# Deeper key/query gather ring, shorter value-load ring, and the second feed-forward bias folded into its matmul as an extra contraction row

A Trainium2 kernel in raw Bass, reviewed for correctness before it was run.

## The reference

~~~python
import numpy as np
import jax
import jax.numpy as jnp
def _softmax(x, axis=-1):
    return jax.nn.softmax(x, axis=axis)
def _gelu(x):
    return jax.nn.gelu(x, approximate=True)
def _silu(x):
    return jax.nn.silu(x)
def _sigmoid(x):
    return jax.nn.sigmoid(x)
def _layernorm(x, axis=-1, eps=1e-05):
    m = jnp.mean(x, axis=axis, keepdims=True)
    v = jnp.var(x, axis=axis, keepdims=True)
    return (x - m) / jnp.sqrt(v + eps)
def _scatter_add(tgt, idx, src, axis=0):
    return tgt.at[idx].add(src)
def _segment_sum(src, seg, n):
    return jax.ops.segment_sum(src, seg, n)
kernel_name = 'mk_gnn_resnorm_d2_gnn_r32_39a6f3'
def setup_inputs(seed: int=0):
    np.random.seed(seed)
    _w = jnp.asarray
    def _rec_inputs():
        import jax
        import jax.numpy as jnp
        _gk = jax.random.key(seed)
        x = -7.329e-05 + 0.9999 * jax.random.normal(jax.random.fold_in(_gk, 1), (10000, 512), jnp.float32)
        _s = jax.random.randint(jax.random.fold_in(_gk, 2), (2500,), 0, 10000, jnp.int32)
        _d = jax.random.randint(jax.random.fold_in(_gk, 3), (2500,), 0, 10000, jnp.int32)
        _loop = jnp.arange(10000, dtype=jnp.int32)
        src = jnp.concatenate([_s, _d, _loop])
        dst = jnp.concatenate([_d, _s, _loop])
        _o = jnp.argsort(dst, stable=True)
        src = src[_o]
        dst = dst[_o]
        return (x, src, dst)
    x, src, dst = _rec_inputs()
    def _L0_gnn_setup():
        import jax, jax.numpy as jnp
        import numpy as np
        N_NODES = 3125
        N_EDGES = 25600
        D = 512
        L = 3
        LN_EPS = 1e-05
        key = jax.random.key(seed)
        ks = jax.random.split(key, 8)
        x = jax.random.normal(ks[0], (N_NODES, D), dtype=jnp.float32)
        edge_index = jax.random.randint(ks[1], (2, N_EDGES), 0, N_NODES, dtype=jnp.int32)
        scale = 1.0 / np.sqrt(D)
        W_l = jax.random.normal(ks[2], (L, D, D), dtype=jnp.float32) * scale
        W_r = jax.random.normal(ks[3], (L, D, D), dtype=jnp.float32) * scale
        b = jax.random.normal(ks[4], (L, D), dtype=jnp.float32) * 0.01
        ln_g = jnp.ones((L, D), dtype=jnp.float32)
        ln_b = jnp.zeros((L, D), dtype=jnp.float32)
        return {'x': x, 'edge_index': edge_index, 'W_l': W_l, 'W_r': W_r, 'b': b, 'ln_g': ln_g, 'ln_b': ln_b}
    _L0_gnn_all = _L0_gnn_setup()
    _L0_gnn_in = {k: v for k, v in _L0_gnn_all.items() if k in ('W_l', 'W_r', 'b', 'ln_g', 'ln_b')}
    del _L0_gnn_all
    def _L1_gnn_setup():
        import jax, jax.numpy as jnp
        import numpy as np
        N, E, DM, H, DFF = (625, 20000, 512, 8, 64)
        DK = DM // H
        def _layernorm(x, g, b, eps=1e-05):
            mu = jnp.mean(x, axis=-1, keepdims=True)
            var = jnp.mean(jnp.square(x - mu), axis=-1, keepdims=True)
            return (x - mu) * jax.lax.rsqrt(var + eps) * g + b
        key = jax.random.key(seed)
        ks = jax.random.split(key, 12)
        s = 0.02
        h = jax.random.normal(ks[0], (N, DM), dtype=jnp.float32)
        src = jax.random.randint(ks[1], (E,), 0, N, dtype=jnp.int32)
        dst = jnp.sort(jax.random.randint(ks[2], (E,), 0, N, dtype=jnp.int32))
        return {'h': h, 'src': src, 'dst': dst, 'Wq': jax.random.normal(ks[3], (DM, DM), dtype=jnp.float32) * s, 'Wk': jax.random.normal(ks[4], (DM, DM), dtype=jnp.float32) * s, 'Wv': jax.random.normal(ks[5], (DM, DM), dtype=jnp.float32) * s, 'Wo': jax.random.normal(ks[6], (DM, DM), dtype=jnp.float32) * s, 'ln1_g': jnp.ones((DM,), jnp.float32), 'ln1_b': jnp.zeros((DM,), jnp.float32), 'ln2_g': jnp.ones((DM,), jnp.float32), 'ln2_b': jnp.zeros((DM,), jnp.float32), 'W1': jax.random.normal(ks[7], (DM, DFF), dtype=jnp.float32) * s, 'b1': jnp.zeros((DFF,), jnp.float32), 'W2': jax.random.normal(ks[8], (DFF, DM), dtype=jnp.float32) * s, 'b2': jnp.zeros((DM,), jnp.float32)}
    _L1_gnn_all = _L1_gnn_setup()
    _L1_gnn_in = {k: v for k, v in _L1_gnn_all.items() if k in ('Wq', 'Wk', 'Wv', 'Wo', 'ln1_g', 'ln1_b', 'ln2_g', 'ln2_b', 'W1', 'b1', 'W2', 'b2')}
    del _L1_gnn_all
    return {'x': x, 'src': src, 'dst': dst, 'L0_gnn_W_l': _L0_gnn_in['W_l'], 'L0_gnn_W_r': _L0_gnn_in['W_r'], 'L0_gnn_b': _L0_gnn_in['b'], 'L0_gnn_ln_g': _L0_gnn_in['ln_g'], 'L0_gnn_ln_b': _L0_gnn_in['ln_b'], 'L1_gnn_Wq': _L1_gnn_in['Wq'], 'L1_gnn_Wk': _L1_gnn_in['Wk'], 'L1_gnn_Wv': _L1_gnn_in['Wv'], 'L1_gnn_Wo': _L1_gnn_in['Wo'], 'L1_gnn_ln1_g': _L1_gnn_in['ln1_g'], 'L1_gnn_ln1_b': _L1_gnn_in['ln1_b'], 'L1_gnn_ln2_g': _L1_gnn_in['ln2_g'], 'L1_gnn_ln2_b': _L1_gnn_in['ln2_b'], 'L1_gnn_W1': _L1_gnn_in['W1'], 'L1_gnn_b1': _L1_gnn_in['b1'], 'L1_gnn_W2': _L1_gnn_in['W2'], 'L1_gnn_b2': _L1_gnn_in['b2']}
def reference(x, src, dst, L0_gnn_W_l, L0_gnn_W_r, L0_gnn_b, L0_gnn_ln_g, L0_gnn_ln_b, L1_gnn_Wq, L1_gnn_Wk, L1_gnn_Wv, L1_gnn_Wo, L1_gnn_ln1_g, L1_gnn_ln1_b, L1_gnn_ln2_g, L1_gnn_ln2_b, L1_gnn_W1, L1_gnn_b1, L1_gnn_W2, L1_gnn_b2):
    import jax
    import jax.numpy as jnp
    def _L0_gnn_ref(x, edge_index, W_l, W_r, b, ln_g, ln_b):
        import jax, jax.numpy as jnp
        import numpy as np
        N_NODES = 3125
        N_EDGES = 25600
        D = 512
        L = 3
        LN_EPS = 1e-05
        src = edge_index[0]
        tgt = edge_index[1]
        n = x.shape[0]
        cnt = jax.ops.segment_sum(jnp.ones((src.shape[0],), x.dtype), tgt, num_segments=n)
        inv_cnt = (1.0 / jnp.maximum(cnt, 1.0))[:, None]
        for i in range(W_l.shape[0]):
            x_in = x
            agg = jax.ops.segment_sum(x[src], tgt, num_segments=n) * inv_cnt
            h = agg @ W_l[i].T + x @ W_r[i].T + b[i]
            mu = jnp.mean(h, axis=-1, keepdims=True)
            var = jnp.mean(jnp.square(h - mu), axis=-1, keepdims=True)
            h = (h - mu) * jax.lax.rsqrt(var + LN_EPS) * ln_g[i] + ln_b[i]
            h = jax.nn.relu(h)
            x = h + x_in
        return x
    def _L1_gnn_ref(h, src, dst, Wq, Wk, Wv, Wo, ln1_g, ln1_b, ln2_g, ln2_b, W1, b1, W2, b2):
        import jax, jax.numpy as jnp
        import numpy as np
        N, E, DM, H, DFF = (625, 20000, 512, 8, 64)
        DK = DM // H
        def _layernorm(x, g, b, eps=1e-05):
            mu = jnp.mean(x, axis=-1, keepdims=True)
            var = jnp.mean(jnp.square(x - mu), axis=-1, keepdims=True)
            return (x - mu) * jax.lax.rsqrt(var + eps) * g + b
        n = h.shape[0]
        q = (h @ Wq).reshape(n, H, DK)
        k = (h @ Wk).reshape(n, H, DK)
        v = (h @ Wv).reshape(n, H, DK)
        e = jnp.einsum('ehd,ehd->eh', k[src], q[dst]) / np.sqrt(DK).astype(np.float32)
        m = jax.ops.segment_max(e, dst, num_segments=n)
        ex = jnp.exp(e - m[dst])
        z = jax.ops.segment_sum(ex, dst, num_segments=n)
        attn = ex / z[dst]
        a = jax.ops.segment_sum(attn[:, :, None] * v[src], dst, num_segments=n)
        a = a.reshape(n, DM)
        o = a @ Wo
        x = _layernorm(h + o, ln1_g, ln1_b)
        f = jax.nn.relu(x @ W1 + b1) @ W2 + b2
        return _layernorm(x + f, ln2_g, ln2_b)
    edge_index = jnp.stack([src, dst])
    x = _layernorm(x + _L0_gnn_ref(x, edge_index, L0_gnn_W_l, L0_gnn_W_r, L0_gnn_b, L0_gnn_ln_g, L0_gnn_ln_b), axis=-1)
    x = _layernorm(x + _L1_gnn_ref(x, src, dst, L1_gnn_Wq, L1_gnn_Wk, L1_gnn_Wv, L1_gnn_Wo, L1_gnn_ln1_g, L1_gnn_ln1_b, L1_gnn_ln2_g, L1_gnn_ln2_b, L1_gnn_W1, L1_gnn_b1, L1_gnn_W2, L1_gnn_b2), axis=-1)
    return x
_drawn_inputs = setup_inputs
def setup_inputs(seed=0):
    import zlib
    import numpy as np
    out = dict(_drawn_inputs(seed))
    spreads = {'L0_gnn_ln_g': (1.0, 0.2),
     'L0_gnn_ln_b': (0.0, 0.1),
     'L1_gnn_ln1_g': (1.0, 0.2),
     'L1_gnn_ln1_b': (0.0, 0.1),
     'L1_gnn_ln2_g': (1.0, 0.2),
     'L1_gnn_ln2_b': (0.0, 0.1),
     'L1_gnn_b1': (0.0, 0.8),
     'L1_gnn_b2': (0.0, 0.1)}
    factors = {'L0_gnn_b': 8.0, 'L1_gnn_Wq': 8.0, 'L1_gnn_Wk': 8.0}
    for name, (base, spread) in spreads.items():
        noise = np.random.default_rng([zlib.crc32(name.encode()), seed]).standard_normal(out[name].shape)
        drawn = base * np.exp(spread * noise) if base else spread * noise
        out[name] = jnp.asarray(drawn.astype(out[name].dtype))
    for name, factor in factors.items():
        out[name] = (out[name] * factor).astype(out[name].dtype)
    return out
~~~

## The kernel before

This version passed the check below.

Parts that the change does not touch are left out, as marked.

~~~python
import numpy as np
import concourse.bass as bass
from concourse import mybir
from contextlib import ExitStack
F32 = mybir.dt.float32
F32R = mybir.dt.float32r
I32 = mybir.dt.int32
ALU = mybir.AluOpType
ACT = mybir.ActivationFunctionType
AX = mybir.AxisListType
P = 128
D = 512
KC = D // P
NODES, EDGES = 10000, 15000
LAYERS, HEADS, DFF = 3, 8, 64
DK = D // HEADS
TS, CB = 8, 12
CS = 6
HS = 3
QS = 4
CU = CB // CS
TT = max(-(-NODES // (P * TS)), -(-EDGES // (P * CB)))
TILES, CHUNKS = TT * TS, TT * CB
NP, EP = TILES * P, CHUNKS * P
AW = D + HEADS
SKIP = 1 << 15
EPS = 1e-5
AHEAD = 3
FAR = 1.0e38
def in_turns(eng, units, stages):
    stages = [(stage, lag, rate[0] if rate else 1) for stage, lag, *rate in stages]
    late = max(-(-lag // (units * rate)) for _, lag, rate in stages)
# ... lines 33 to 49 left out
def build(nc, t, out):
    ctx = ExitStack()
    with ctx:
        def sem(name):
            return ctx.enter_context(nc.semaphore(name))
        def ring(name, n):
            return [sem(f"{name}{i}") for i in range(n)]
        def dram(name, shape, dt=F32):
            return nc.dram_tensor(name, shape, dt, kind="Internal").ap()
# ... lines 59 to 86 left out
        eps = sb("eps", [P, 1])
        ends_i = sb("ends_i", [CHUNKS, 4], I32)
        ends_f = sb("ends_f", [CHUNKS, 4])
        first_bc = sb("first_bc", [CHUNKS, CHUNKS], I32)
        last_bc = sb("last_bc", [CHUNKS, CHUNKS], I32)
        carry_m = sb("carry_m", [CHUNKS, CHUNKS])
        back_m = sb("back_m", [CHUNKS, CHUNKS])
        fixt = sb("fixt", [CHUNKS, 2])
        fix_i = sb("fix_i", [CHUNKS, 1], I32)
        ones_r = sb("ones_r", [P, P], F32R)
        onesf = sb("onesf", [P, P])
        drow = sb("drow", [CHUNKS, P], I32)
        e_all = sb("e_all", [P, CHUNKS, HEADS])
        shared = top[0]
        G = sb("G", [P, CS, D])
        Ghi = sb("Ghi", [P, HS, D], F32R)
        Glo = sb("Glo", [P, HS, D], F32R)
        E = sb("E", [P, HS, P], F32R)
        O = sb("O", [P, CS, AW])
        edges_end = top[0]
# ... lines 107 to 145 left out
        a_hi = sb("a_hi", [P, 2, D], F32R)
        a_lo = sb("a_lo", [P, 2, D], F32R)
        a_st = sb("a_st", [P, 2, 6])
        a_mv = sb("a_mv", [P, 2, 2])
        a_sd = sb("a_sd", [P, 2, 3])
        assert top[0] <= weights
        top[0] = shared
        b_k = sb("b_k", [P, QS, D])
        b_q = sb("b_q", [P, QS, D])
        v_h = sb("v_h", [P, TS, D])
        b_kq = sb("b_kq", [P, 2, D])
        v_hi = sb("v_hi", [P, 2, D], F32R)
        v_lo = sb("v_lo", [P, 2, D], F32R)
        v_o = sb("v_o", [P, 4, D])
        values_end = top[0]
        top[0] = weights + 4 * KC * D * 2
        m_e = sb("m_e", [CHUNKS, HEADS, P])
        m_f = sb("m_f", [CHUNKS, HEADS, P])
        m_new = sb("m_new", [CHUNKS, HEADS, P])
# ... lines 165 to 184 left out
        d_a = sb("d_a", [P, 4, AW])
        d_z = sb("d_z", [P, 4, 2, HEADS])
        d_h = sb("d_h", [P, 4, D])
        d_n = sb("d_n", [P, 2, D])
        d_hi = sb("d_hi", [P, 2, D], F32R)
        d_lo = sb("d_lo", [P, 2, D], F32R)
        d_s1 = sb("d_s1", [P, 2, D])
        d_y = sb("d_y", [P, TS, D])
        d_yt = sb("d_yt", [P, 2, D])
        d_f = sb("d_f", [DFF, 2, P])
        d_st = sb("d_st", [P, 6, 6])
        d_mv = sb("d_mv", [P, 6, 2])
        d_sd = sb("d_sd", [P, 6, 3])
        d_n2 = sb("d_n2", [P, 4, D])
        b2_hi = sb("b2_hi", [1, D], F32R)
        b2_lo = sb("b2_lo", [1, D], F32R)
        d_end = top[0]
        top[0] = weights + 4 * KC * D
        d_s2 = sb("d_s2", [P, 2, D])
        assert top[0] <= weights + 8 * KC * D
        top[0] = weights + 12 * KC * D
        d_s3 = sb("d_s3", [P, 2, D])
        w1 = sb("w1", [P, KC, DFF])
        w2 = sb("w2", [DFF, D])
        b1c = sb("b1c", [DFF, 1])
        b1s = sb("b1s", [DFF, 1])
        ln1_b = sb("ln1_b", [P, KC])
        assert top[0] <= weights + 16 * KC * D
        top[0] = weights + 20 * KC * D
        d_o = sb("d_o", [P, 4, D])
        assert top[0] <= weights + 24 * KC * D
        assert d_end <= weights, (d_end, weights)
        top[0] = rows_end
# ... lines 218 to 221 left out
        bank = [ctx.enter_context(nc.psum_tensor(f"bank{i}", [P, 512], F32)) for i in range(8)]
# ... lines 223 to 225 left out
        w_in, w_hi, w_lo = map(sem, ("w_in", "w_hi", "w_lo"))
        r_in = sem("r_in")
        gathered, scattered, lrow_out = ring("gathered", CS), ring("scattered", CS), ring("lrow_out", CS)
        z_in, z_out, zr_in = ring("z_in", 4), ring("z_out", 4), ring("zr_in", 4)
        b_in, z_tp, z_hi, z_lo, z_mm, z_ev, get2_set = map(
            sem, ("b_in", "z_tp", "z_hi", "z_lo", "z_mm", "z_ev", "get2_set"))
        get_set, put_set, hi_done, lo_done, eq_done, summed, out_main, out_extra = map(
            sem, ("get_set", "put_set", "hi_done", "lo_done", "eq_done", "summed", "out_main", "out_extra"))
        lr_in, carried, fix_in, fixed, fix_out = map(sem, ("lr_in", "carried", "fix_in", "fixed", "fix_out"))
        ring8, ring4, store4 = ring("ring8", 8), ring("ring4", 4), ring("store4", 4)
        xr_in = ring("xr_in", 4)
        inv_max, inv_done, an_done, tposed, nhi, nlo, mm_done, h_done = map(
            sem, ("inv_max", "inv_done", "an_done", "tposed", "nhi", "nlo", "mm_done", "h_done"))
        bn, ag, sd_done, rc, rs_done, nrm, g_mul, g_add, y_done = map(
            sem, ("bn", "ag", "sd_done", "rc", "rs_done", "nrm", "g_mul", "g_add", "y_done"))
        h_out, qk_out = ring("h_out", 4), ring("qk_out", 4)
        a_add, q_ev, k_ev = map(sem, ("a_add", "q_ev", "k_ev"))
        kq_in = ring("kq_in", QS)
        v_tp, v_hid, v_lod, v_mm, v_out, b_mul, b_red = map(sem, ("v_tp", "v_hid", "v_lod", "v_mm", "v_out", "b_mul", "b_red"))
        m_step, m_pe, m_act, ends_out, ends_in = map(sem, ("m_step", "m_pe", "m_act", "ends_out", "ends_in"))
        gx_done, ex_split, b2_split, b1_mm, b1_sum = map(sem, ("gx_done", "ex_split", "b2_split", "b1_mm", "b1_sum"))
        f_tp, f_t, f_1, f_r, f_2 = map(sem, ("f_tp", "f_t", "f_1", "f_r", "f_2"))
        s2_done, s3_done, o_done, nrm2, g_mul2, g_add2 = map(
            sem, ("s2_done", "s3_done", "o_done", "nrm2", "g_mul2", "g_add2"))
        ln2 = [sem(f"ln2_{n}") for n in ("bn", "ag", "sd", "rc", "rs")]
        ln3 = [sem(f"ln3_{n}") for n in ("bn", "ag", "sd", "rc", "rs")]
        ln1 = [bn, ag, sd_done, rc, rs_done]
        A0, D0 = LAYERS * TILES, (LAYERS + 1) * TILES
        XR_D = LAYERS * 2 * TT
        R4_A = LAYERS * 2 * TT * 16
        R4_D = R4_A + 2 * TT * 32
        ST_V, ST_D = LAYERS * 2 * TT, (LAYERS + 1) * 2 * TT
        def rows(i, s):
            return bass.ds((i * TS + s) * P, P)
        block = ctx.enter_context(nc.Block())
        @block.sync
        def _(eng):
# ... lines 263 to 286 left out
            for l in range(LAYERS):
# ... lines 288 to 309 left out
                def load(i, s):
                    g = (l * TT + i) * TS + s
                    wait(eng, an_done, g - 3)
                    eng.dma_start(ain[:, s % 4, :], agg[rows(i, s), :]).then_inc(ring4[s % 4], 16)
                def store(i, s):
                    g = (l * TT + i) * TS + s
                    eng.wait_ge(y_done, g + 1)
                    eng.dma_start(xs[rows(i, s), :], y[:, s % 4, :]).then_inc(store4[s % 4], 16)
                def load_x(i, s):
                    wait(eng, y_done, (l * TT + i) * TS + s - 3)
                    eng.dma_start(xin[:, s % 4, :], x_now[rows(i, s), :]).then_inc(xr_in[s % 4], 16)
                def load_z(i, s):
                    wait(eng, h_done, (l * TT + i) * TS + s - 3)
                    eng.dma_start(zin[:, s % 4, :], zs[rows(i, s), :]).then_inc(zr_in[s % 4], 16)
                in_turns(eng, TS, [(load, 0), (load_z, 5), (load_x, 8), (store, 12)])
            eng.wait_ge(w_lo, 2 * LAYERS + 2)
            load_weights(0, t["L1_gnn_Wv"])
            load_weights(1, t["L1_gnn_Wo"])
            def a_load(i, s):
                g = i * TS + s
                wait(eng, a_add, g - 3)
                eng.wait_ge(store4[s % 4], 16 * (2 * ((LAYERS - 1) * TT + i) + s // 4 + 1))
                eng.dma_start(a_x3[:, s % 4, :], xs[rows(i, s), :]).then_inc(ring4[s % 4], 16)
                eng.dma_start(a_x0[:, s % 4, :], t["x"][rows(i, s), :]).then_inc(ring4[s % 4], 16)
            def a_store_h(i, s):
                eng.wait_ge(nrm, A0 + i * TS + s + 1)
                eng.dma_start(hs[rows(i, s), :], a_h[:, s % 4, :]).then_inc(h_out[s % 4], 16)
            def a_store_qk(i, s):
                g = i * TS + s
                eng.wait_ge(q_ev, g + 1)
                eng.dma_start(qs[rows(i, s), :], a_q[:, s % 4, :]).then_inc(qk_out[s % 4], 16)
                eng.wait_ge(k_ev, g + 1)
                eng.dma_start(ks[rows(i, s), :], a_k[:, s % 4, :]).then_inc(qk_out[s % 4], 16)
            in_turns(eng, TS, [(a_load, 0), (a_store_h, 6), (a_store_qk, 11)])
            def v_load(i, s):
                wait(eng, v_tp, i * TS + s - 7)
                eng.wait_ge(h_out[s % 4], 16 * (2 * i + s // 4 + 1))
                eng.dma_start(v_h[:, s, :], hs[rows(i, s), :]).then_inc(ring8[s], 16)
            def v_store(i, s):
                eng.wait_ge(v_out, i * TS + s + 1)
                eng.dma_start(vs[rows(i, s), :], v_o[:, s % 4, :]).then_inc(store4[s % 4], 16)
            in_turns(eng, TS, [(v_load, 0), (v_store, 10)])
            eng.wait_ge(m_step, 14)
            eng.dma_start(ends_m, m_ce[:, :, :].rearrange("p a h -> p (a h)")).then_inc(ends_out, 16)
            eng.wait_ge(ends_out, 16)
            eng.dma_start(m_ends[:, :, :, :].rearrange("p c a h -> p (c a h)"),
                          ends_m.rearrange("c w -> (c w)").unsqueeze(0).broadcast_to([CHUNKS, 2 * CHUNKS * HEADS])
                          ).then_inc(ends_in, 16)
            for k, name in enumerate(("L1_gnn_ln1_g", "L1_gnn_ln1_b", "L1_gnn_ln2_g", "L1_gnn_ln2_b", "L1_gnn_b2")):
                eng.dma_start(rows_bc[:, k], t[name].broadcast_to([P, D])).then_inc(r_in, 16)
            in_turns(eng, CB, [(lambda i, s: save_last_row(3, i, s), 0)])
            carries(3)
            eng.dma_start(w1[:, :, :], t["L1_gnn_W1"].rearrange("(k p) n -> p k n", p=P)).then_inc(r_in, 16)
            eng.dma_start(w2[:, :], t["L1_gnn_W2"]).then_inc(r_in, 16)
            eng.dma_start(b1c[:, :], t["b1_col"]).then_inc(r_in, 16)
            eng.dma_start(ln1_b[:, :], t["ln1_b_cols"]).then_inc(r_in, 16)
            def d_load(i, s):
                g = i * TS + s
                wait(eng, an_done, A0 + g - 3)
                eng.dma_start(d_a[:, s % 4, :], agg[rows(i, s), :]).then_inc(ring4[s % 4], 16)
            def d_load_h(i, s):
                wait(eng, h_done, A0 + i * TS + s - 3)
                eng.dma_start(d_h[:, s % 4, :], hs[rows(i, s), :]).then_inc(xr_in[s % 4], 16)
            def d_load_again(i, s):
                wait(eng, s3_done, i * TS + s - 3)
                eng.dma_start(d_h2[:, s % 4, :], hs[rows(i, s), :]).then_inc(zr_in[s % 4], 16)
            def d_store(i, s):
                eng.wait_ge(o_done, i * TS + s + 1)
                eng.dma_start(out[rows(i, s), :], d_o[:, s % 4, :]).then_inc(store4[s % 4], 16)
            in_turns(eng, TS, [(d_load, 0), (d_load_h, 5), (d_load_again, 16), (d_store, 21)])
            for s in range(4):
                eng.wait_ge(store4[s], 16 * (ST_D + 2 * TT))
        @block.gpsimd
        def _(eng):
# ... lines 384 to 388 left out
            eng.affine_select(out=ident[:, :], in_=ident[:, :], compare_op=ALU.not_equal, fill=1.0,
                              base=0, pattern=[[-1, P]], channel_multiplier=1).then_inc(prep, 1)
            eng.memset(onesf[:, :], 1.0).then_inc(prep, 1)
            eng.wait_ge(tables, 7)
            eng.affine_select(out=carry_m[:, :], in_=carry_m[:, :], compare_op=ALU.is_gt, fill=0.0,
# ... lines 394 to 396 left out
            def aggregate(a, source):
# ... lines 398 to 435 left out
                eng.indirect_dma_start(
                    out=agg, out_offset=bass.IndirectOffsetOnAxis(ap=fix_i[:, 0:1], axis=0),
                    in_=fy[:, :], in_offset=None, bounds_check=last_row, oob_is_err=False).then_inc(fix_out, 16)
                eng.wait_ge(fix_out, 16 * (a + 1))
            for l in range(LAYERS):
                for s in range(4):
                    wait(eng, store4[s], 16 * 2 * TT * l)
                aggregate(l, t["x"] if l == 0 else xs)
                eng.wait_ge(r_in, 16 * 2 * (l + 1))
                def affine(i, s):
                    g = (l * TT + i) * TS + s
                    eng.wait_ge(nrm, g + 1)
                    eng.tensor_tensor(hn[:, s % 4, :], hn[:, s % 4, :], rows_bc[:, 1, :], ALU.mult).then_inc(g_mul, 1)
                    eng.wait_ge(g_mul, g + 1)
                    eng.tensor_tensor(hn[:, s % 4, :], hn[:, s % 4, :], rows_bc[:, 2, :], ALU.add).then_inc(g_add, 1)
                in_turns(eng, TS, [(affine, 0)])
            for s in range(4):
                eng.wait_ge(store4[s], 16 * 2 * TT * LAYERS)
            def a_sums(i, s):
                g = i * TS + s
                eng.wait_ge(ring4[s % 4], R4_A + 32 * (2 * i + s // 4 + 1))
                wait(eng, nrm, A0 + g - 3)
                eng.tensor_tensor(a_sum[:, s % 4, :], a_x3[:, s % 4, :], a_x0[:, s % 4, :], ALU.add).then_inc(a_add, 1)
            in_turns(eng, TS, [(a_sums, 0)])
            for s in range(4):
                eng.wait_ge(qk_out[s], 32 * 2 * TT)
            def gather_kq(i, s):
                g = i * CB + s
                wait(eng, b_mul, g - 3)
                if s % CS == 0:
                    eng.tensor_copy(get_now[:, s:s + CS], src_i[:, bass.ds(g, CS)]).then_inc(get_set, 1)
                    eng.tensor_copy(get_now2[:, s:s + CS], dst_i[:, bass.ds(g, CS)]).then_inc(get2_set, 1)
                    eng.wait_ge(get_set, (LAYERS * TT + i) * CU + s // CS + 1)
                    eng.wait_ge(get2_set, i * CU + s // CS + 1)
                eng.sem_inc(pool_go, 1)
                for tile, row, source in ((b_k, get_now, ks), (b_q, get_now2, qs)):
                    eng.indirect_dma_start(
                        out=tile[:, s % QS, :], out_offset=None, in_=source,
                        in_offset=bass.IndirectOffsetOnAxis(ap=row[:, s:s + 1], axis=0)).then_inc(kq_in[s % QS], 16)
            in_turns(eng, CB, [(gather_kq, 0)])
            for s in range(4):
                eng.wait_ge(store4[s], 16 * (ST_V + 2 * TT))
            eng.wait_ge(b_mul, CHUNKS)
            aggregate(3, vs)
            eng.wait_ge(r_in, 16 * (2 * LAYERS + 9))
            def attention(i, s):
                g = i * TS + s
# ... lines 483 to 488 left out
            def gain1(i, s):
                eng.wait_ge(nrm, D0 + i * TS + s + 1)
                eng.tensor_tensor(d_y[:, s, :], d_y[:, s, :], rows_bc[:, 0, :], ALU.mult).then_inc(g_mul, 1)
            def gain2(i, s):
                eng.wait_ge(nrm2, i * TS + s + 1)
                eng.tensor_tensor(d_n2[:, s % 4, :], d_n2[:, s % 4, :], rows_bc[:, 2, :], ALU.mult).then_inc(g_mul2, 1)
            def offset2(i, s):
                eng.wait_ge(g_mul2, i * TS + s + 1)
                eng.tensor_tensor(d_n2[:, s % 4, :], d_n2[:, s % 4, :], rows_bc[:, 3, :], ALU.add).then_inc(g_add2, 1)
            in_turns(eng, TS, [(gain1, 7), (gain2, 15), (attention, 1), (offset2, 15)])
        @block.tensor
        def _(eng):
            eng.wait_ge(prep, 3)
            def segment_sums(a, i, s):
                g = (a * TT + i) * CB + s
                o = s % 2
                eng.wait_ge(eq_done, g + 1)
                eng.wait_ge(hi_done, g + 1)
                wait(eng, out_main, g - 1)
                eng.matmul(bank[o][:, 0:D], E[:, s % HS, :], Ghi[:, s % HS, :], start=True, stop=False)
                eng.wait_ge(lo_done, g + 1)
                eng.matmul(bank[o][:, 0:D], E[:, s % HS, :], Glo[:, s % HS, :], start=False, stop=True)
                wait(eng, out_extra, g - 1)
                if a < 3:
                    last = eng.matmul(bank[2 + o][:, 0:HEADS], E[:, s % HS, :], ones_r[:, 0:HEADS], start=True, stop=True)
                else:
                    c = bass.ds(i * CB + s, 1)
                    eng.matmul(bank[2 + o][:, 0:HEADS], E[:, s % HS, :], ex_hi[:, c, :].rearrange("p c h -> p (c h)"), start=True, stop=False)
                    last = eng.matmul(bank[2 + o][:, 0:HEADS], E[:, s % HS, :], ex_lo[:, c, :].rearrange("p c h -> p (c h)"), start=False, stop=True)
                last.then_inc(summed, 1)
            def carry(a):
                eng.wait_ge(prep, 5)
                eng.wait_ge(out_main, CHUNKS * (a + 1))
                eng.wait_ge(out_extra, CHUNKS * (a + 1))
                eng.wait_ge(lr_in, 16 * (a + 1))
                eng.matmul(bank[0][0:CHUNKS, 0:D], carry_m[:, :], lr[:, 0:D], start=True, stop=True).then_inc(carried, 1)
                eng.matmul(bank[2][0:CHUNKS, 0:HEADS], carry_m[:, :], lr[:, D:AW], start=True, stop=True).then_inc(carried, 1)
                eng.wait_ge(fixed, 2 * (a + 1))
            def transpose4(into, tile):
# ... lines 528 to 583 left out
                wait(eng, k_ev, g - 1)
                product3(bank[4 + o][:, :], [(a_hi[:, o, :], a_lo[:, o, :], 1)]).then_inc(mm_done, 1)
            in_turns(eng, TS, [(a_transposes, 3), (a_products, 5)])
            eng.wait_ge(w_lo, 2 * LAYERS + 3)
            eng.wait_ge(k_ev, TILES)
            eng.wait_ge(q_ev, TILES)
            def v_transposes(i, s):
                g = i * TS + s
                wait(eng, v_lod, g - 1)
                eng.wait_ge(ring8[s], 16 * (i + 1))
                transpose4(bank[s % 2], v_h[:, s, :]).then_inc(v_tp, 1)
            def v_products(i, s):
                g = i * TS + s
                wait(eng, v_out, g - 1)
                eng.wait_ge(v_lod, g + 1)
                product3(bank[2 + s % 2][:, :], [(v_hi[:, s % 2, :], v_lo[:, s % 2, :], 0)]).then_inc(v_mm, 1)
            in_turns(eng, TS, [(v_transposes, 0), (v_products, 2)])
            eng.wait_ge(b_red, CHUNKS)
            for n in range(HEADS):
                eng.transpose(bank[4 + n // 4][0:CHUNKS, (n % 4) * P:(n % 4 + 1) * P], e_all[:, :, n],
# ... lines 604 to 608 left out
            eng.wait_ge(m_step, 24)
            eng.wait_ge(ex_split, 1)
            in_turns(eng, CB, [(lambda i, s: segment_sums(3, i, s), 0)])
            carry(3)
            eng.wait_ge(r_in, 16 * (2 * LAYERS + 9))
            for k in range(KC):
                last = eng.matmul(bank[5][0:DFF, 0:1], w1[:, k, :], ln1_b[:, k:k + 1], start=k == 0, stop=k == KC - 1)
            last.then_inc(b1_mm, 1)
            eng.wait_ge(w_hi, 2 * LAYERS + 4)
            eng.wait_ge(w_lo, 2 * LAYERS + 4)
# ... lines 619 to 634 left out
            def f_first(i, s):
                g = i * TS + s
                wait(eng, f_r, g)
                eng.wait_ge(f_t, g + 1)
                for k in range(KC):
                    last = eng.matmul(bank[5][0:DFF, 0:P], w1[:, k, :], d_yt[:, s % 2, k * P:(k + 1) * P],
                                      start=k == 0, stop=k == KC - 1)
                last.then_inc(f_1, 1)
            def f_second(i, s):
                g = i * TS + s
                wait(eng, s2_done, g - 1)
                eng.matmul(bank[6 + s % 2][:, :], ones_r[0:1, :], b2_hi[:, :], start=True, stop=False)
                eng.matmul(bank[6 + s % 2][:, :], ones_r[0:1, :], b2_lo[:, :], start=False, stop=False)
                eng.wait_ge(f_r, g + 1)
                eng.matmul(bank[6 + s % 2][:, :], d_f[:, s % 2, :], w2[:, :], start=False, stop=True).then_inc(f_2, 1)
            eng.wait_ge(b2_split, 3)
            eng.wait_ge(b1_sum, 1)
            in_turns(eng, TS, [(f_second, 12), (d_transposes, 2), (d_products, 4), (f_first, 10), (f_transposes, 8)])
        @block.scalar
        def _(eng):
            eng.wait_ge(eps_set, 1)
            def split_hi(a, i, s):
                g = (a * TT + i) * CB + s
                if a == 3:
                    eng.wait_ge(gx_done, i * CB + s + 1)
                else:
                    eng.wait_ge(gathered[s % CS], 16 * ((a * TT + i) * CU + s // CS + 1))
                wait(eng, summed, g - HS + 1)
                eng.activation(Ghi[:, s % HS, :], (Gx if a == 3 else G)[:, s % CS, :], ACT.Copy).then_inc(hi_done, 1)
            def take_sums(a, i, s):
                g = (a * TT + i) * CB + s
                eng.wait_ge(summed, g + 1)
                wait(eng, scattered[s % CS], 16 * ((a * TT + i) * CU + s // CS))
                wait(eng, lrow_out[s % CS], 16 * ((a * TT + i) * CU + s // CS))
                eng.activation(O[:, s % CS, 0:D], bank[s % 2][:, 0:D], ACT.Copy).then_inc(out_main, 1)
            def deviation(i, s, sems, base, sd_t, mv_t, n):
                eng.wait_ge(sems[1], base + i * TS + s + 1)
                eng.activation(sd_t[:, n, 0:1], mv_t[:, n, 1:2], ACT.Sqrt, bias=eps[:, 0:1]).then_inc(sems[2], 1)
            for l in range(LAYERS):
                if l == 0:
                    eng.wait_ge(w_in, 32)
                    eng.activation(whi[:, 1], wraw[:, 1], ACT.Copy).then_inc(w_hi, 1)
                    eng.dma_start(dst_bc[:, :], t["dst_row"].broadcast_to([P, EP])).then_inc(bc_in, 16)
                    eng.wait_ge(zero_set, 1)
# ... lines 679 to 742 left out
            def v_split(i, s):
                g = i * TS + s
                eng.wait_ge(v_tp, g + 1)
                wait(eng, v_mm, g - 1)
                eng.activation(v_hi[:, s % 2, :], bank[s % 2][:, :], ACT.Copy).then_inc(v_hid, 1)
            def v_finish(i, s):
                eng.wait_ge(v_mm, i * TS + s + 1)
                wait(eng, store4[s % 4], 16 * (ST_V + 2 * i + s // 4))
                eng.activation(v_o[:, s % 4, :], bank[2 + s % 2][:, :], ACT.Copy).then_inc(v_out, 1)
            in_turns(eng, TS, [(v_split, 1), (v_finish, 3)])
            eng.wait_ge(m_step, 24)
            eng.activation(ex[:, :, :], e_all[:, :, :], ACT.Exp, scale=1.0 / DK ** 0.5).then_inc(m_act, 1)
            eng.wait_ge(m_act, 1)
            eng.activation(ex_hi[:, :, :], ex[:, :, :], ACT.Copy).then_inc(m_act, 1)
            in_turns(eng, CB, [(lambda i, s: split_hi(3, i, s), 0), (lambda i, s: take_sums(3, i, s), 2 - 1)])
            eng.wait_ge(fix_out, 16 * 4)
            eng.wait_ge(r_in, 16 * (2 * LAYERS + 9))
            eng.activation(whi[:, 0], wraw[:, 1], ACT.Copy).then_inc(w_hi, 1)
            def d_split(i, s):
                g = D0 + i * TS + s
                eng.wait_ge(tposed, g + 1)
                wait(eng, mm_done, g - 1)
                eng.activation(d_hi[:, s % 2, :], bank[s % 2][:, :], ACT.Copy).then_inc(nhi, 1)
            def d_norm1(i, s):
                g = i * TS + s
# ... lines 768 to 771 left out
            def f_take(i, s):
                g = i * TS + s
                eng.wait_ge(f_tp, g + 1)
                wait(eng, f_1, g - 1)
                eng.activation(d_yt[:, s % 2, :], bank[4][:, :], ACT.Copy).then_inc(f_t, 1)
            def f_relu(i, s):
                g = i * TS + s
                eng.wait_ge(f_1, g + 1)
                wait(eng, f_2, g - 1)
                eng.activation(d_f[:, s % 2, :], bank[5][0:DFF, 0:P], ACT.Relu, bias=b1s[:, 0:1]).then_inc(f_r, 1)
            def d_norm2(i, s):
                g = i * TS + s
                eng.wait_ge(ln2[4], g + 1)
                wait(eng, s3_done, g - 3)
                eng.activation(d_n2[:, s % 4, :], d_s2[:, s % 2, :], ACT.Identity, bias=d_sd[:, 2 + s % 2, 2:3],
                               scale=d_sd[:, 2 + s % 2, 1:2]).then_inc(nrm2, 1)
            def d_norm3(i, s):
                g = i * TS + s
                eng.wait_ge(ln3[4], g + 1)
                wait(eng, store4[s % 4], 16 * (ST_D + 2 * i + s // 4))
                eng.activation(d_o[:, s % 4, :], d_s3[:, s % 2, :], ACT.Identity, bias=d_sd[:, 4 + s % 2, 2:3],
                               scale=d_sd[:, 4 + s % 2, 1:2]).then_inc(o_done, 1)
            eng.wait_ge(b2_split, 1)
            eng.activation(b2_hi[:, :], rows_bc[0:1, 4, :], ACT.Copy).then_inc(b2_split, 1)
            eng.wait_ge(b1_sum, 1)
            in_turns(eng, TS, [
                (f_take, 9), (f_relu, 11), (d_split, 3), (d_norm1, 6), (d_norm2, 14), (d_norm3, 17),
                (lambda i, s: deviation(i, s, ln1, D0, d_sd, d_mv, s % 2), 5),
                (lambda i, s: deviation(i, s, ln2, 0, d_sd, d_mv, 2 + s % 2), 13),
                (lambda i, s: deviation(i, s, ln3, 0, d_sd, d_mv, 4 + s % 2), 16)])
        @block.vector
        def _(eng):
            eng.memset(eps[:, :], EPS).then_inc(eps_set, 1)
# ... lines 805 to 809 left out
            eng.scalar_tensor_tensor(out=put_i[:, :], in0=same[:, :], scalar=float(SKIP), in1=dst_f[:, :],
                                     op0=ALU.mult, op1=ALU.add).then_inc(tables, 1)
            eng.tensor_tensor(fixt[:, 0:1], ends_f[:, 0:1], ends_f[:, 2:3], ALU.is_equal).then_inc(m_step, 1)
            eng.tensor_tensor(fixt[:, 1:2], ends_f[:, 0:1], ends_f[:, 3:4], ALU.is_equal).then_inc(m_step, 1)
            eng.wait_ge(m_step, 2)
            eng.scalar_tensor_tensor(out=fixt[:, 1:2], in0=fixt[:, 1:2], scalar=-1.0, in1=fixt[:, 0:1],
                                     op0=ALU.add, op1=ALU.mult).then_inc(m_step, 1)
            eng.wait_ge(m_step, 3)
            eng.tensor_scalar(fixt[:, 0:1], fixt[:, 1:2], float(SKIP), float(SKIP), ALU.mult, ALU.add).then_inc(m_step, 1)
            eng.wait_ge(m_step, 4)
            eng.tensor_tensor(fix_i[:, :], fixt[:, 0:1], ends_f[:, 0:1], ALU.add).then_inc(tables, 1)
            eng.tensor_scalar(carry_m[:, :], first_bc[:, :], ends_f[:, 1:2], None, ALU.is_equal).then_inc(tables, 1)
            eng.tensor_scalar(back_m[:, :], last_bc[:, :], ends_f[:, 0:1], None, ALU.is_equal).then_inc(tables, 1)
            eng.wait_ge(prep, 3)
            eng.tensor_copy(ones_r[:, :], onesf[:, :]).then_inc(m_step, 1)
            def weights_lo(n, halves, source=None):
                for k, w in enumerate(halves):
                    eng.wait_ge(w_hi, n + k + 1)
                    eng.tensor_tensor(wlo[:, w], wraw[:, w if source is None else source], whi[:, w].bitcast(F32), ALU.subtract).then_inc(w_lo, 1)
            def equal_edges(a, i, s):
                g = (a * TT + i) * CB + s
# ... lines 831 to 976 left out
            flat = [x[:, :, :].rearrange("p h e -> p (h e)") for x in (m_new, m_e, m_f, m_end)]
            eng.tensor_tensor_scan(flat[2], flat[0], flat[1], -FAR, ALU.add, ALU.max).then_inc(m_step, 1)
            eng.wait_ge(m_step, 12)
            eng.tensor_tensor_scan(flat[1][:, ::-1], flat[3][:, ::-1], flat[2][:, ::-1], -FAR, ALU.add, ALU.max).then_inc(m_step, 1)
            eng.wait_ge(m_step, 13)
            eng.tensor_copy(m_ce[:, 0, :], m_f[:, :, P - 1])
            eng.tensor_copy(m_ce[:, 1, :], m_e[:, :, 0]).then_inc(m_step, 1)
            eng.wait_ge(ends_in, 16)
            for k, mask in enumerate((m_prev, m_next)):
                eng.tensor_tensor(m_ends[:, :, k], m_ends[:, :, k], mask[:, :].unsqueeze(2).broadcast_to([CHUNKS, CHUNKS, HEADS]),
                                  ALU.add).then_inc(m_step, 1)
                eng.wait_ge(m_step, 15 + 2 * k)
                eng.tensor_reduce(m_c[:, k, :], m_ends[:, :, k].rearrange("p c h -> p h c"), AX.X, ALU.max).then_inc(m_step, 1)
            eng.wait_ge(m_step, 18)
            for k, mask in enumerate((m_first, m_last)):
                eng.tensor_tensor(m_t[:, :, :], mask[:, :].unsqueeze(1).broadcast_to([CHUNKS, HEADS, P]),
                                  m_c[:, k, :].unsqueeze(2).broadcast_to([CHUNKS, HEADS, P]), ALU.add).then_inc(m_step, 1)
                eng.wait_ge(m_step, 19 + 2 * k)
                eng.tensor_tensor(m_e[:, :, :], m_e[:, :, :], m_t[:, :, :], ALU.max).then_inc(m_step, 1)
                eng.wait_ge(m_step, 20 + 2 * k)
            eng.wait_ge(m_pe, 2 * HEADS)
            for k in range(2):
                half = e_all[:, :, 4 * k:4 * k + 4].rearrange("p c h -> p h c")
                eng.tensor_tensor(half, half, bank[6 + k][:, 0:4 * CHUNKS].rearrange("p (h c) -> p h c", h=4), ALU.subtract).then_inc(m_step, 1)
            eng.wait_ge(m_act, 2)
            eng.tensor_tensor(ex_lo[:, :, :], ex[:, :, :], ex_hi[:, :, :].bitcast(F32), ALU.subtract).then_inc(ex_split, 1)
            in_turns(eng, CB, [(weigh, 0), (lambda i, s: equal_edges(3, i, s), 1), (lambda i, s: split_lo(3, i, s), 1),
                               (lambda i, s: take_extra(3, i, s), 2)])
            fix(3)
            eng.wait_ge(r_in, 16 * (2 * LAYERS + 9))
            eng.tensor_tensor(rows_bc[0:1, 4, :], rows_bc[0:1, 4, :], rows_bc[0:1, 1, :], ALU.add).then_inc(b2_split, 1)
            eng.wait_ge(b1_mm, 1)
            eng.tensor_tensor(b1s[:, :], b1c[:, :], bank[5][0:DFF, 0:1], ALU.add).then_inc(b1_sum, 1)
            weights_lo(2 * LAYERS + 3, (0,), 1)
            eng.wait_ge(b2_split, 2)
            eng.tensor_tensor(b2_lo[:, :], rows_bc[0:1, 4, :], b2_hi[:, :].bitcast(F32), ALU.subtract).then_inc(b2_split, 1)
            def inverse_weight(i, s):
                g = TILES + i * TS + s
                eng.wait_ge(ring4[s % 4], R4_D + 16 * (2 * i + s // 4 + 1))
                eng.tensor_scalar(d_z[:, s % 4, 0, :], d_a[:, s % 4, D:AW], 1e-30, None, ALU.max).then_inc(inv_max, 1)
                eng.wait_ge(inv_max, g + 1)
                eng.reciprocal(d_z[:, s % 4, 1, :], d_z[:, s % 4, 0, :]).then_inc(inv_done, 1)
            def d_split_lo(i, s):
                eng.wait_ge(nhi, D0 + i * TS + s + 1)
                eng.tensor_tensor(d_lo[:, s % 2, :], bank[s % 2][:, :], d_hi[:, s % 2, :].bitcast(F32), ALU.subtract).then_inc(nlo, 1)
            def add1(i, s):
                g = i * TS + s
# ... lines 1024 to 1026 left out
                wait(eng, nrm, D0 + g - 1)
                eng.tensor_tensor(d_s1[:, o, :], bank[2 + o][:, :], d_h[:, s % 4, :], ALU.add).then_inc(h_done, 1)
            def add2(i, s):
                g = i * TS + s
                o = s % 2
                eng.wait_ge(f_2, g + 1)
                wait(eng, nrm2, g - 1)
                eng.tensor_tensor(d_s2[:, o, :], bank[6 + o][:, :], d_y[:, s, :], ALU.add).then_inc(s2_done, 1)
            def add3(i, s):
                g = i * TS + s
                eng.wait_ge(g_add2, g + 1)
                eng.wait_ge(zr_in[s % 4], 16 * (XR_D + 2 * i + s // 4 + 1))
                wait(eng, o_done, g - 1)
                eng.tensor_tensor(d_s3[:, s % 2, :], d_n2[:, s % 4, :], d_h2[:, s % 4, :], ALU.add).then_inc(s3_done, 1)
            moments1, mean_variance1, invert1, shift1 = norm_steps(
                D0, ln1, lambda s: d_s1[:, s % 2, :], lambda s: d_st[:, s % 2, :],
# ... lines 1043 to 1062 left out
_SAME = ["L0_gnn_b", "L0_gnn_ln_g", "L0_gnn_ln_b", "L1_gnn_Wq", "L1_gnn_Wk", "L1_gnn_Wv", "L1_gnn_Wo",
         "L1_gnn_W1", "L1_gnn_W2"]
_ROWS = ["L1_gnn_ln1_g", "L1_gnn_ln1_b", "L1_gnn_ln2_g", "L1_gnn_ln2_b", "L1_gnn_b2"]
def kernel(**inputs):
# ... lines 1067 to 1099 left out
    t = {n: nc.dram_tensor("in_" + n, v.shape, mybir.dt.from_np(v.dtype), kind="ExternalInput").ap()
         for n, v in arrays.items()}
    out = nc.dram_tensor("out", (NP, D), F32, kind="ExternalOutput").ap()
# ... lines 1103 to 1106 left out
~~~

## The change

The edit deepens the gather ring for the per-edge key and query rows from four slots to six, and pays for it by cutting the value-phase tile `v_h` from eight slots to four. The combined bias b2 + ln1_b no longer enters PSUM through two one-row float32r matmuls. It becomes row 64 of `w2`, matched by a constant row of ones in `d_f`, so each tile needs a single fp32 matmul. With that bias path gone, `ones_r` and `onesf` shrink to eight columns and the hi/lo bias tiles and their handshakes disappear.

~~~diff
--- before.py
+++ after.py
@@ -16,9 +16,9 @@
 DK = D // HEADS
 TS, CB = 8, 12
 CS = 6
 HS = 3
-QS = 4
+QS = 6
 CU = CB // CS
 TT = max(-(-NODES // (P * TS)), -(-EDGES // (P * CB)))
 TILES, CHUNKS = TT * TS, TT * CB
 NP, EP = TILES * P, CHUNKS * P
@@ -92,10 +92,10 @@
         carry_m = sb("carry_m", [CHUNKS, CHUNKS])
         back_m = sb("back_m", [CHUNKS, CHUNKS])
         fixt = sb("fixt", [CHUNKS, 2])
         fix_i = sb("fix_i", [CHUNKS, 1], I32)
-        ones_r = sb("ones_r", [P, P], F32R)
-        onesf = sb("onesf", [P, P])
+        ones_r = sb("ones_r", [P, HEADS], F32R)
+        onesf = sb("onesf", [P, HEADS])
         drow = sb("drow", [CHUNKS, P], I32)
         e_all = sb("e_all", [P, CHUNKS, HEADS])
         shared = top[0]
         G = sb("G", [P, CS, D])
@@ -151,9 +151,9 @@
         assert top[0] <= weights
         top[0] = shared
         b_k = sb("b_k", [P, QS, D])
         b_q = sb("b_q", [P, QS, D])
-        v_h = sb("v_h", [P, TS, D])
+        v_h = sb("v_h", [P, 4, D])
         b_kq = sb("b_kq", [P, 2, D])
         v_hi = sb("v_hi", [P, 2, D], F32R)
         v_lo = sb("v_lo", [P, 2, D], F32R)
         v_o = sb("v_o", [P, 4, D])
@@ -190,23 +190,21 @@
         d_lo = sb("d_lo", [P, 2, D], F32R)
         d_s1 = sb("d_s1", [P, 2, D])
         d_y = sb("d_y", [P, TS, D])
         d_yt = sb("d_yt", [P, 2, D])
-        d_f = sb("d_f", [DFF, 2, P])
+        d_f = sb("d_f", [DFF + 1, 2, P])
         d_st = sb("d_st", [P, 6, 6])
         d_mv = sb("d_mv", [P, 6, 2])
         d_sd = sb("d_sd", [P, 6, 3])
         d_n2 = sb("d_n2", [P, 4, D])
-        b2_hi = sb("b2_hi", [1, D], F32R)
-        b2_lo = sb("b2_lo", [1, D], F32R)
         d_end = top[0]
         top[0] = weights + 4 * KC * D
         d_s2 = sb("d_s2", [P, 2, D])
         assert top[0] <= weights + 8 * KC * D
         top[0] = weights + 12 * KC * D
         d_s3 = sb("d_s3", [P, 2, D])
         w1 = sb("w1", [P, KC, DFF])
-        w2 = sb("w2", [DFF, D])
+        w2 = sb("w2", [DFF + 1, D])
         b1c = sb("b1c", [DFF, 1])
         b1s = sb("b1s", [DFF, 1])
         ln1_b = sb("ln1_b", [P, KC])
         assert top[0] <= weights + 16 * KC * D
@@ -231,9 +229,9 @@
             sem, ("b_in", "z_tp", "z_hi", "z_lo", "z_mm", "z_ev", "get2_set"))
         get_set, put_set, hi_done, lo_done, eq_done, summed, out_main, out_extra = map(
             sem, ("get_set", "put_set", "hi_done", "lo_done", "eq_done", "summed", "out_main", "out_extra"))
         lr_in, carried, fix_in, fixed, fix_out = map(sem, ("lr_in", "carried", "fix_in", "fixed", "fix_out"))
-        ring8, ring4, store4 = ring("ring8", 8), ring("ring4", 4), ring("store4", 4)
+        v_in, ring4, store4 = ring("v_in", 4), ring("ring4", 4), ring("store4", 4)
         xr_in = ring("xr_in", 4)
         inv_max, inv_done, an_done, tposed, nhi, nlo, mm_done, h_done = map(
             sem, ("inv_max", "inv_done", "an_done", "tposed", "nhi", "nlo", "mm_done", "h_done"))
         bn, ag, sd_done, rc, rs_done, nrm, g_mul, g_add, y_done = map(
@@ -242,9 +240,9 @@
         a_add, q_ev, k_ev = map(sem, ("a_add", "q_ev", "k_ev"))
         kq_in = ring("kq_in", QS)
         v_tp, v_hid, v_lod, v_mm, v_out, b_mul, b_red = map(sem, ("v_tp", "v_hid", "v_lod", "v_mm", "v_out", "b_mul", "b_red"))
         m_step, m_pe, m_act, ends_out, ends_in = map(sem, ("m_step", "m_pe", "m_act", "ends_out", "ends_in"))
-        gx_done, ex_split, b2_split, b1_mm, b1_sum = map(sem, ("gx_done", "ex_split", "b2_split", "b1_mm", "b1_sum"))
+        gx_done, ex_split, b2_sum, b1_mm, b1_sum = map(sem, ("gx_done", "ex_split", "b2_sum", "b1_mm", "b1_sum"))
         f_tp, f_t, f_1, f_r, f_2 = map(sem, ("f_tp", "f_t", "f_1", "f_r", "f_2"))
         s2_done, s3_done, o_done, nrm2, g_mul2, g_add2 = map(
             sem, ("s2_done", "s3_done", "o_done", "nrm2", "g_mul2", "g_add2"))
         ln2 = [sem(f"ln2_{n}") for n in ("bn", "ag", "sd", "rc", "rs")]
@@ -341,15 +339,15 @@
                 eng.wait_ge(k_ev, g + 1)
                 eng.dma_start(ks[rows(i, s), :], a_k[:, s % 4, :]).then_inc(qk_out[s % 4], 16)
             in_turns(eng, TS, [(a_load, 0), (a_store_h, 6), (a_store_qk, 11)])
             def v_load(i, s):
-                wait(eng, v_tp, i * TS + s - 7)
+                wait(eng, v_tp, i * TS + s - 3)
                 eng.wait_ge(h_out[s % 4], 16 * (2 * i + s // 4 + 1))
-                eng.dma_start(v_h[:, s, :], hs[rows(i, s), :]).then_inc(ring8[s], 16)
+                eng.dma_start(v_h[:, s % 4, :], hs[rows(i, s), :]).then_inc(v_in[s % 4], 16)
             def v_store(i, s):
                 eng.wait_ge(v_out, i * TS + s + 1)
                 eng.dma_start(vs[rows(i, s), :], v_o[:, s % 4, :]).then_inc(store4[s % 4], 16)
-            in_turns(eng, TS, [(v_load, 0), (v_store, 10)])
+            in_turns(eng, TS, [(v_load, 0), (v_store, 8)])
             eng.wait_ge(m_step, 14)
             eng.dma_start(ends_m, m_ce[:, :, :].rearrange("p a h -> p (a h)")).then_inc(ends_out, 16)
             eng.wait_ge(ends_out, 16)
             eng.dma_start(m_ends[:, :, :, :].rearrange("p c a h -> p (c a h)"),
@@ -359,9 +357,9 @@
                 eng.dma_start(rows_bc[:, k], t[name].broadcast_to([P, D])).then_inc(r_in, 16)
             in_turns(eng, CB, [(lambda i, s: save_last_row(3, i, s), 0)])
             carries(3)
             eng.dma_start(w1[:, :, :], t["L1_gnn_W1"].rearrange("(k p) n -> p k n", p=P)).then_inc(r_in, 16)
-            eng.dma_start(w2[:, :], t["L1_gnn_W2"]).then_inc(r_in, 16)
+            eng.dma_start(w2[0:DFF, :], t["L1_gnn_W2"]).then_inc(r_in, 16)
             eng.dma_start(b1c[:, :], t["b1_col"]).then_inc(r_in, 16)
             eng.dma_start(ln1_b[:, :], t["ln1_b_cols"]).then_inc(r_in, 16)
             def d_load(i, s):
                 g = i * TS + s
@@ -460,9 +458,9 @@
             for s in range(4):
                 eng.wait_ge(qk_out[s], 32 * 2 * TT)
             def gather_kq(i, s):
                 g = i * CB + s
-                wait(eng, b_mul, g - 3)
+                wait(eng, b_mul, g - QS + 1)
                 if s % CS == 0:
                     eng.tensor_copy(get_now[:, s:s + CS], src_i[:, bass.ds(g, CS)]).then_inc(get_set, 1)
                     eng.tensor_copy(get_now2[:, s:s + CS], dst_i[:, bass.ds(g, CS)]).then_inc(get2_set, 1)
                     eng.wait_ge(get_set, (LAYERS * TT + i) * CU + s // CS + 1)
@@ -509,9 +507,9 @@
                 eng.wait_ge(lo_done, g + 1)
                 eng.matmul(bank[o][:, 0:D], E[:, s % HS, :], Glo[:, s % HS, :], start=False, stop=True)
                 wait(eng, out_extra, g - 1)
                 if a < 3:
-                    last = eng.matmul(bank[2 + o][:, 0:HEADS], E[:, s % HS, :], ones_r[:, 0:HEADS], start=True, stop=True)
+                    last = eng.matmul(bank[2 + o][:, 0:HEADS], E[:, s % HS, :], ones_r[:, :], start=True, stop=True)
                 else:
                     c = bass.ds(i * CB + s, 1)
                     eng.matmul(bank[2 + o][:, 0:HEADS], E[:, s % HS, :], ex_hi[:, c, :].rearrange("p c h -> p (c h)"), start=True, stop=False)
                     last = eng.matmul(bank[2 + o][:, 0:HEADS], E[:, s % HS, :], ex_lo[:, c, :].rearrange("p c h -> p (c h)"), start=False, stop=True)
@@ -589,10 +587,10 @@
             eng.wait_ge(q_ev, TILES)
             def v_transposes(i, s):
                 g = i * TS + s
                 wait(eng, v_lod, g - 1)
-                eng.wait_ge(ring8[s], 16 * (i + 1))
-                transpose4(bank[s % 2], v_h[:, s, :]).then_inc(v_tp, 1)
+                eng.wait_ge(v_in[s % 4], 16 * (2 * i + s // 4 + 1))
+                transpose4(bank[s % 2], v_h[:, s % 4, :]).then_inc(v_tp, 1)
             def v_products(i, s):
                 g = i * TS + s
                 wait(eng, v_out, g - 1)
                 eng.wait_ge(v_lod, g + 1)
@@ -642,13 +640,11 @@
                 last.then_inc(f_1, 1)
             def f_second(i, s):
                 g = i * TS + s
                 wait(eng, s2_done, g - 1)
-                eng.matmul(bank[6 + s % 2][:, :], ones_r[0:1, :], b2_hi[:, :], start=True, stop=False)
-                eng.matmul(bank[6 + s % 2][:, :], ones_r[0:1, :], b2_lo[:, :], start=False, stop=False)
                 eng.wait_ge(f_r, g + 1)
-                eng.matmul(bank[6 + s % 2][:, :], d_f[:, s % 2, :], w2[:, :], start=False, stop=True).then_inc(f_2, 1)
-            eng.wait_ge(b2_split, 3)
+                eng.matmul(bank[6 + s % 2][:, :], d_f[:, s % 2, :], w2[:, :], start=True, stop=True).then_inc(f_2, 1)
+            eng.wait_ge(b2_sum, 2)
             eng.wait_ge(b1_sum, 1)
             in_turns(eng, TS, [(f_second, 12), (d_transposes, 2), (d_products, 4), (f_first, 10), (f_transposes, 8)])
         @block.scalar
         def _(eng):
@@ -777,9 +773,9 @@
             def f_relu(i, s):
                 g = i * TS + s
                 eng.wait_ge(f_1, g + 1)
                 wait(eng, f_2, g - 1)
-                eng.activation(d_f[:, s % 2, :], bank[5][0:DFF, 0:P], ACT.Relu, bias=b1s[:, 0:1]).then_inc(f_r, 1)
+                eng.activation(d_f[0:DFF, s % 2, :], bank[5][0:DFF, 0:P], ACT.Relu, bias=b1s[:, 0:1]).then_inc(f_r, 1)
             def d_norm2(i, s):
                 g = i * TS + s
                 eng.wait_ge(ln2[4], g + 1)
                 wait(eng, s3_done, g - 3)
@@ -790,10 +786,8 @@
                 eng.wait_ge(ln3[4], g + 1)
                 wait(eng, store4[s % 4], 16 * (ST_D + 2 * i + s // 4))
                 eng.activation(d_o[:, s % 4, :], d_s3[:, s % 2, :], ACT.Identity, bias=d_sd[:, 4 + s % 2, 2:3],
                                scale=d_sd[:, 4 + s % 2, 1:2]).then_inc(o_done, 1)
-            eng.wait_ge(b2_split, 1)
-            eng.activation(b2_hi[:, :], rows_bc[0:1, 4, :], ACT.Copy).then_inc(b2_split, 1)
             eng.wait_ge(b1_sum, 1)
             in_turns(eng, TS, [
                 (f_take, 9), (f_relu, 11), (d_split, 3), (d_norm1, 6), (d_norm2, 14), (d_norm3, 17),
                 (lambda i, s: deviation(i, s, ln1, D0, d_sd, d_mv, s % 2), 5),
@@ -1003,14 +997,13 @@
             in_turns(eng, CB, [(weigh, 0), (lambda i, s: equal_edges(3, i, s), 1), (lambda i, s: split_lo(3, i, s), 1),
                                (lambda i, s: take_extra(3, i, s), 2)])
             fix(3)
             eng.wait_ge(r_in, 16 * (2 * LAYERS + 9))
-            eng.tensor_tensor(rows_bc[0:1, 4, :], rows_bc[0:1, 4, :], rows_bc[0:1, 1, :], ALU.add).then_inc(b2_split, 1)
+            eng.tensor_tensor(w2[DFF:DFF + 1, :], rows_bc[DFF:DFF + 1, 4, :], rows_bc[DFF:DFF + 1, 1, :], ALU.add).then_inc(b2_sum, 1)
+            eng.memset(d_f[DFF:DFF + 1, :, :], 1.0).then_inc(b2_sum, 1)
             eng.wait_ge(b1_mm, 1)
             eng.tensor_tensor(b1s[:, :], b1c[:, :], bank[5][0:DFF, 0:1], ALU.add).then_inc(b1_sum, 1)
             weights_lo(2 * LAYERS + 3, (0,), 1)
-            eng.wait_ge(b2_split, 2)
-            eng.tensor_tensor(b2_lo[:, :], rows_bc[0:1, 4, :], b2_hi[:, :].bitcast(F32), ALU.subtract).then_inc(b2_split, 1)
             def inverse_weight(i, s):
                 g = TILES + i * TS + s
                 eng.wait_ge(ring4[s % 4], R4_D + 16 * (2 * i + s // 4 + 1))
                 eng.tensor_scalar(d_z[:, s % 4, 0, :], d_a[:, s % 4, D:AW], 1e-30, None, ALU.max).then_inc(inv_max, 1)
~~~

## The check

The check is the build for the chip, then a run in the instruction-level simulator with its race detector on. The run must end, and the outputs must be finite and agree with the reference within bounds. The ways it can end:

A. it passes
B. a data race: two accesses to the same memory (SBUF, PSUM or DRAM) that nothing orders, a PSUM bank conflict among them
C. a semaphore race: a wait that different increments can meet, or an increment or clear that is not ordered with a wait and can change what the wait sees
D. deadlock or hang: instructions wait on each other for ever, whether the build finds the cycle, the simulator stops, or the run times out
E. NaN or inf turns up in an output or on the way
F. wrong values: finite, but they differ from the reference by more than the check allows
G. a read of memory that was never written or still holds another tile's data, or an access out of bounds
H. the build refuses the kernel: no space, an operand or instruction that the hardware rules do not allow, or a check of the builder such as low-precision accumulation
I. the chip stops the program with an error

## The review, before the run

Sizes used: TT = 10, TILES = 80, CHUNKS = 120.

**Gather ring, QS = 6.** The gather for chunk g overwrites the slot of g-6. `wait(eng, b_mul, g - QS + 1)` requires b_mul >= g-5, so chunk g-6 has been multiplied, and its multiply should have waited for both DMAs. The index slice `get_now[:, s:s + CS]` is rewritten when s % 6 == 0. Its last readers were chunks g-12 to g-7, all covered by the same wait. Six divides CB = 12, so each `kq_in` slot receives 2 × 32 per trip. The consumer's wait is in the part not shown. It must use CB // QS; a literal 3 per trip would wait for 128 on trip 1 when only 96 can arrive, and hang. This is the place that deserves the least trust. The ring, the tiles and the producer are all written in terms of QS.

**SBUF layout.** `b_k` and `b_q` grow by 4096 bytes each and `v_h` shrinks by 8192, so `b_kq` and everything after it, including `values_end`, keep their offsets from `shared`. `v_h` now covers 24576..32768, which was its own slots 4 to 7. Sync loaded those slots with no more protection than now, straight after its last `k_ev` wait. The gathers newly cover 16384..24576, formerly `v_h` slots 0 to 3. They start after `eng.wait_ge(qk_out[s], 32 * 2 * TT)` on every slot, which puts all q and k evacuations and stores behind them. In aggregate 3, G waits for b_mul = 120, and Ghi follows vector through `gx_done`. `ones_r` and `onesf` free 960 bytes and the bias tiles free 4096, so the asserts only loosen.

**Value ring.** Load g waits v_tp >= g-3, so tile g-4 has been transposed before its slot is reused. `v_in[s % 4]` gets two loads per trip, and `16 * (2 * i + s // 4 + 1)` matches this. For a hang: load t needs transpose t-4, which sits behind product t-7, v_out of t-9 and store t-13. With lag 8, store t-13 is issued at turn t-5, so there is no cycle. Lag 8 over 8 units drains in exactly one extra trip.

**Bias row.** `rows_bc` is loaded by broadcast to all 128 partitions, so row 64 holds the same b2 and ln1_b as row 0. Inputs and output all start at partition 64. Vector writes `w2[DFF:DFF + 1, :]` and memsets both slots of `d_f` row 64, one increment each. PE waits `b2_sum` >= 2 before the feed-forward loop. `w2` rows 0..63 arrive under r_in = 16 × 15, which PE has already waited for. `f_relu` writes only `d_f[0:DFF]`, so the ones survive all 80 tiles. No contraction row is unwritten.

**Early memset over shared space.** `d_f` was first written by scalar, after its `fix_out` wait. Vector now writes it right after its own r_in wait. Reaching 240 needs the four DMAs that sync issues after `carries(3)`. `d_load` reads `agg` with no wait on the fix-up of its own, so `carries(3)` must already wait for it. The memset therefore follows the scatter of `fy`. The `w2` row lies over the finished max-phase buffers, which vector itself worked through.

**Removed handshakes.** Scalar still waits b1_sum, which vector raises after both new writes. Vector's dropped wait on scalar protected the operands of the removed `b2_lo` subtract; `weights_lo` keeps its `w_hi` wait.

**Matmul and numerics.** K = 65, M = 128, N = 512 in fp32 fits one bank; per the Trainium skill's PSUM page a matmul output is limited to that. The matmul is now its own group with `start=True, stop=True`. `s2_done` still guards reuse of banks 6 and 7. Adding 1.0 × (b2 + ln1_b) in fp32 is at least as accurate as the hi/lo split.

**Ones tile.** The remaining visible matmul needs [128, 8], which is exactly the new shape. A hidden wider use would stop the build, but every visible other use has been removed.

**Semaphores.** Two more for `kq_in`, four fewer for the load ring.

Chances: A 87%, B 4%, C 1%, D 3%, E 0.5%, F 1.5%, G 1%, H 1.5%, I 0.5%.

Forecast: A

## The result

The version passed the check.

## Why

**Gather ring.** The gather for chunk g reuses the slot of chunk g-6. `wait(eng, b_mul, g - QS + 1)` asks for g-5 multiplies, so chunks 0 to g-6 have been read. `g - QS` would ask for one fewer and let the DMA overwrite rows that vector may still be reading. Keeping `g - 3` would have been safe, but the ring would run no deeper than four.

The slot count also changes the semaphore arithmetic. With 12 chunks per trip, each `kq_in` slot now gets two uses per trip, not three. A consumer still counting three would wait for 128 at the first chunk of trip 1. By then 64 + 32 = 96 has arrived, and the next gather into that slot waits for that same multiply. The consumer's wait lies in lines left out above. The pass shows that it fits the new depth, not how it is written.

**Space.** `b_k` and `b_q` gain 8192 bytes per partition together and `v_h` loses 8192, so `b_kq` and the tiles after it keep their distance from `shared`. `b_q` now reaches bytes that held `v_h` slots 0 to 3. Gathers start only after `eng.wait_ge(qk_out[s], 32 * 2 * TT)` on all four slots. The last `ks` store on `qk_out[3]` is issued by sync after its waits on `nrm`, `q_ev` and `k_ev` for the last tile. The gathers therefore inherit those waits.

**Value ring.** Load g reuses the slot of tile g-4, and `wait(eng, v_tp, i * TS + s - 3)` requires that tile's transpose. Keeping `- 7` with four slots would have let the DMA write a tile not yet transposed. The PE side counts two loads per slot and trip: `16 * (2 * i + s // 4 + 1)`. With store lag 8, the store that load t depends on (tile t-13) is issued five turns earlier.

**Bias row.** `f_second` contracts over 65 partitions, so row 64 of both operands must be written. Vector writes `w2[DFF:DFF + 1, :]` and `d_f[DFF:DFF + 1, :, :]`, one increment each, and PE waits `b2_sum` for 2. Waiting for 1 would not wait for the memset's own increment. Without the memset the wait for 2 would never end, and with the wait lowered to match, row 64 of `d_f` would lack its ones. `f_relu` writes only `d_f[0:DFF, ...]`, so the ones last through all 80 tiles.

`rows_bc` is broadcast over the partitions, so row 64 carries the bias. Vector's write comes before its `b1_mm` wait, and PE issues the `b1_mm` matmul before waiting on `b2_sum`, so there is no cycle.

**PSUM.** The old group opened with a bias matmul. The remaining matmul now has `start=True, stop=True`. Left at `start=False`, it could have added to the bank's earlier contents.

**Not settled.** The early memset of `d_f` is safe only if vector's waits before it, the last being `r_in` >= 240, imply that the earlier users of those bytes are finished. In the review's argument this rests on what `carries(3)` waits for, also in lines left out. The pass supports it without showing the line. Whether six slots are faster is not run.

## On a chip

The pass says nothing about speed on a chip, and no chip run is shown. The Trainium skill's DMA page warns that two DMAs in flight on one semaphore can meet an intermediate count early. `v_in` avoids this because each slot's next load waits for the transpose, while `kq_in` takes two gathers per slot and is safe only if its consumer waits for both, a wait in lines left out above.

## The review in hindsight

The forecast was right. The deciding step was to recount each resized ring from its tile, its producer wait and its uses per trip: `b_mul >= g-5` against slot g-6, and `v_tp >= g-3` against slot g-4. The second was to follow the new contraction row from its two writers to the `b2_sum` wait of 2 and to check that `f_relu` leaves row 64 alone.

The review also named the place it trusted least, the `kq_in` consumer, and worked out in numbers how a literal 3 would fail there (128 awaited, 96 available).

One argument was thinner than it read. For the bytes that the gathers newly cover, it said that the `qk_out` waits put "all q and k evacuations and stores behind them". This does not name the stores from `a_h`, which count on `h_out`. A full `qk_out` shows that sync passed the point where those stores were issued. Whether `a_h` shares those bytes depends on lines left out. The pass shows that no race was found there, so the gap did not affect the forecast.

## What to carry to other kernels

When a ring changes depth, recompute three things together: the producer's reuse distance, the uses of each slot per trip in every wait on its semaphores, and which older tiles lie under the bytes it newly covers. When a bias becomes an extra contraction row, check that the row is written in both operands and in every slot, that the matmul waits for both writes, and that later writers stop short of it. When the matmul that opened a PSUM group is removed, the next one must take over its start flag.
